# A change to a kernel

A Trainium2 kernel in raw Bass. Each change is traced through the code before it is run; then its result is given, and at the end why.

## The inputs

The reference program's inputs, by name, type and shape:

~~~text
x: float32 [8, 512, 512]
ctx_768: float32 [8, 512, 384]
L0_xattn_Wv: float32 [256, 512]
L0_xattn_bv: float32 [256]
L0_xattn_Wt: float32 [256, 384]
L0_xattn_bt: float32 [256]
L0_ffn_w1: float32 [2048, 512]
L0_ffn_conv_w: float32 [2048, 1, 3]
L0_ffn_conv_b: float32 [2048]
L0_ffn_w2: float32 [512, 2048]
L1_xattn_w_q: float32 [512, 512]
L1_xattn_b_q: float32 [512]
L1_xattn_w_k: float32 [384, 512]
L1_xattn_b_k: float32 [512]
L1_xattn_w_v: float32 [384, 512]
L1_xattn_b_v: float32 [512]
L1_xattn_w_o: float32 [512, 512]
L1_xattn_b_o: float32 [512]
L1_ffn_W_r: float32 [512, 512]
L1_ffn_W_k: float32 [512, 512]
L1_ffn_W_v: float32 [512, 512]
L1_ffn_mu_r: float32 [512]
L1_ffn_mu_k: float32 [512]
~~~

## The kernel

This version passes the check below. Parts that the changes do not touch are left out, as marked.

~~~python
from contextlib import ExitStack
import numpy as np
import concourse.bass as bass
from concourse import mybir
F32 = mybir.dt.float32
F16 = mybir.dt.float16
BF16 = mybir.dt.bfloat16
ALU = mybir.AluOpType
ACT = mybir.ActivationFunctionType
AX = mybir.AxisListType
P = 128
B, S, D = 8, 512, 512
DC, H0, F = 384, 256, 2048
NH, DH = 16, 32
TT = S // P
KD, KC, KH, KF = D // P, DC // P, H0 // P, F // P
NG = 4
# ... lines 18 to 20 left out
WS = 64.0
# ... lines 22 to 24 left out
    def __init__(self, sem, per, by=1, credited=None):
        self.sem, self.per, self.by = sem, per, by
# ... lines 27 to 30 left out
    def wait(self, eng, b, k):
        n = self.count(b, k)
        if isinstance(n, int) and n <= 1:
            return
        eng.wait_ge(self.sem, n)
        if not isinstance(n, int) and eng.engine in (mybir.EngineType.Pool, mybir.EngineType.DVE, mybir.EngineType.SP):
            eng.nop(nofuse=True)
def program(nc, x_d, ctx_d, wv_d, bv_d, wt_d, bt_d, w1_d, cw_d, cb_d, w2_d,
            wq_d, bq_d, wk_d, bk_d, wvv_d, bvv_d, wo_d, bo_d, wr_d, wkk_d, wvo_d, mur_d, muk_d, out_d):
    with ExitStack() as ctx:
        X = ctx.enter_context(nc.sbuf_tensor("X", [P, B * TT * D], F32))
        ident = ctx.enter_context(nc.sbuf_tensor("ident", [P, P], F32))
        ones = ctx.enter_context(nc.sbuf_tensor("ones", [P, P], F32))
        mhalf = ctx.enter_context(nc.sbuf_tensor("mhalf", [P, TT], F32))
        banks = [ctx.enter_context(nc.psum_tensor(f"bank{i}", [P, 512], F32)) for i in range(8)]
        def tile(b, q):
            return X[:, bass.ds(b * (TT * D) + q * D, D)]
# ... lines 48 to 61 left out
def norm_tools(env, a, sem, tally, load=None, parts=False):
# ... lines 63 to 66 left out
    def stats(e, b, q):
        if load is not None and q == 0:
            load.wait(e, b, 1)
        e.bn_stats(st[:, q, :], tile(b, q)).then_inc(s_st.sem, 1)
    def moments(e, b):
        for q in range(TT):
            s_st.wait(e, b, q + 1)
            e.bn_aggr(mv[:, q, :], st[:, q, :]).then_inc(s_mv.sem, 1)
    def normalise(e, b, tiles=range(TT)):
        if 0 in tiles:
            s_rstd.wait(e, b, 1)
            s_T.wait(e, b, 0)
        for q in tiles:
            e.tensor_scalar(z[:, q, :], tile(b, q), mv[:, q, 0:1], rstd[:, q:q + 1],
                            ALU.subtract, ALU.mult).then_inc(s_z.sem, 1)
# ... lines 82 to 86 left out
    def pool(e, b):
        s_mv.wait(e, b, TT)
        s_z.wait(e, b, 0)
        e.tensor_scalar(ve[:, :], mv[:, :, 1], EPS_LN, None, ALU.add).then_inc(s_ve.sem, 1)
        s_ve.wait(e, b, 1)
        e.tensor_tensor(rstd[:, :], ve[:, :], env["mhalf"][:, :], ALU.pow).then_inc(s_rstd.sem, 1)
    def chunk(e, b, c, bank, src=None):
        for q in range(TT):
            last = e.transpose(bank[:, q * P:(q + 1) * P], (src or z)[:, q, c * P:(c + 1) * P], env["ident"][:, :])
        last.then_inc(s_T.sem, 1)
# ... lines 97 to 104 left out
def load_split(items, s_raw, s_hi, s_lo):
# ... lines 106 to 108 left out
    def scalar(e, which=range(len(items))):
        for n in which:
            src, stage, hi, lo = items[n]
            e.wait_ge(s_raw[n], 16)
            e.activation(hi, stage, ACT.Copy, scale=WS).then_inc(s_hi, 1)
    def vector(e, which=range(len(items))):
        for n in which:
            src, stage, hi, lo = items[n]
            e.wait_ge(s_hi, n + 1)
            e.scalar_tensor_tensor(lo, stage, WS, hi, ALU.mult, ALU.subtract).then_inc(s_lo, 1)
# ... lines 119 to 122 left out
def cosine_attention(env, x_d, ctx_d, wv_d, bv_d, wt_d, bt_d, raw, w1_d, w2_d):
    nc, X, tile, banks, ident, ones = (env[k] for k in ("nc", "X", "tile", "banks", "ident", "ones"))
    with ExitStack() as ctx:
        sb = lambda n, shape, dt=F32: ctx.enter_context(nc.sbuf_tensor("a_" + n, shape, dt))
        sem = lambda n: ctx.enter_context(nc.semaphore("a_" + n))
        a = dict(st=sb("st", [P, TT, 6]), mv=sb("mv", [P, TT, 2]), ve=sb("ve", [P, TT]), rstd=sb("rstd", [P, TT]),
                 z=sb("z", [P, TT, D]))
        zh, zl = sb("zh", [P, KD, S], F16), sb("zl", [P, KD, S], F16)
        cf, ch, cl = sb("cf", [P, KC, S]), sb("ch", [P, KC, S], F16), sb("cl", [P, KC, S], F16)
        wvh, wvl = sb("wvh", [P, KD * H0], F16), sb("wvl", [P, KD * H0], F16)
        wth, wtl = sb("wth", [P, KC * H0], F16), sb("wtl", [P, KC * H0], F16)
        bias = sb("bias", [P, 2 * KH])
# ... lines 135 to 143 left out
        s_hi, s_lo, s_bias, s_const, s_ws = (sem(n) for n in ("hi", "lo", "bias", "const", "ws"))
        s_raw, s_next = [sem(f"raw{i}") for i in range(2)], [sem(f"next{i}") for i in range(2)]
        s_zh, s_zl = tally("zh", KD), tally("zl", KD)
# ... lines 147 to 152 left out
        stats, moments, normalise, ln_p, chunk, ln_t, s_T, s_z, s_rstd = norm_tools(env, a, sem, tally, s_x, parts=True)
# ... lines 154 to 161 left out
        def _(e):
# ... lines 163 to 166 left out
            e.dma_start(bias[:, 0:KH], bv_d).then_inc(s_bias, 16)
            e.dma_start(bias[:, KH:2 * KH], bt_d).then_inc(s_bias, 16)
# ... lines 169 to 177 left out
        def _(e):
# ... lines 179 to 184 left out
            def context(b):
                s_ch.wait(e, b, 1)
                e.tensor_tensor(cl[:, :, :], cf[:, :, :], ch[:, :, :], ALU.subtract).then_inc(s_cl.sem, 1)
            def split(b):
                s_dot.wait(e, b, 0)
                for i, m in enumerate(order):
                    s_ph.wait(e, b, i + 1)
                    e.tensor_tensor(pl[:, m, :], pf[:, m, :], ph[:, m, :], ALU.subtract).then_inc(s_pl.sem, 1)
            def add(b):
                for q in range(TT):
                    s_y.wait(e, b, q + 1)
                    e.tensor_tensor(tile(b, q), tile(b, q), y[:, q % 2, :], ALU.add).then_inc(s_add.sem, 1)
# ... lines 197 to 207 left out
        def _(e):
            def high(b, c):
                s_proj.wait(e, b, 0)
                s_T.wait(e, b, c + 1)
                e.activation(zh[:, c, :], T[c % 2][:, :], ACT.Copy).then_inc(s_zh.sem, 1)
            def project(b):
# ... lines 214 to 216 left out
                for i, m in enumerate(order):
# ... lines 218 to 221 left out
                    e.activation(ph[:, m, :], pf[:, m, :], ACT.Copy).then_inc(s_ph.sem, 1)
            def context(b):
                s_cf.wait(e, b, 1)
                s_proj.wait(e, b, KH - 2 * KH)
                e.activation(ch[:, :, :], cf[:, :, :], ACT.Copy).then_inc(s_ch.sem, 1)
# ... lines 227 to 255 left out
        def _(e):
            def low(b, c):
                s_zh.wait(e, b, c + 1)
                e.tensor_tensor(zl[:, c, :], T[c % 2][:, :], zh[:, c, :], ALU.subtract).then_inc(s_zl.sem, 1)
            def square(b, chunks):
                s_norm.wait(e, b, 0)
                for i in chunks:
                    m = order[i]
                    s_pf.wait(e, b, i + 1)
                    e.tensor_tensor(sq[:, m, :], pf[:, m, :], pf[:, m, :], ALU.mult).then_inc(s_sq.sem, 1)
# ... lines 266 to 271 left out
            def reciprocals(b):
                s_w.wait(e, b, 0)
                s_root.wait(e, b, 1)
                e.reciprocal(rt[:, :], nt[:, :]).then_inc(s_rec.sem, 1)
                s_root.wait(e, b, 2)
                e.reciprocal(rv[:, :], nv[:, :]).then_inc(s_rec.sem, 1)
# ... lines 278 to 282 left out
            def weigh(b, q):
# ... lines 284 to 286 left out
                e.tensor_tensor(y[:, q % 2, :], DB[q][:, :], w[:, q % 2, :], ALU.mult).then_inc(s_y.sem, 1)
# ... lines 288 to 322 left out
        def _(e):
            e.wait_ge(s_const, 4)
            def project(b):
                s_y.wait(e, b, 0)
                for i, m in enumerate(order):
# ... lines 328 to 330 left out
                    if i == KH:
                        s_zl.wait(e, b, KD)
                    s_pf.wait(e, b, max(i - 1, 0))
                    k, wh, wl, ih, il = (KD, wvh, wvl, zh, zl) if v else (KC, wth, wtl, ch, cl)
                    for c in range(k):
                        cols = slice(c * H0 + (m % KH) * P, c * H0 + (m % KH + 1) * P)
# ... lines 337 to 353 left out
            def dots(b, q):
                s_pl.wait(e, b, 2 * KH)
                s_y.wait(e, b, 0)
                for m in range(KH):
                    rows = slice(q * P, (q + 1) * P)
# ... lines 359 to 362 left out
            def transposed(b, c):
                s_z.wait(e, b, TT)
                s_zl.wait(e, b, max(c - 1, 0))
                chunk(e, b, c, T[c % 2])
# ... lines 367 to 382 left out
def ternary_ffn(env, raw, w1_d, cw_d, cb_d, w2_d):
    nc, X, tile, banks, ident, ones = (env[k] for k in ("nc", "X", "tile", "banks", "ident", "ones"))
    with ExitStack() as ctx:
        sb = lambda n, shape, dt=F32: ctx.enter_context(nc.sbuf_tensor("f_" + n, shape, dt))
        sem = lambda n: ctx.enter_context(nc.semaphore("f_" + n))
# ... lines 388 to 392 left out
        zh, zl = sb("zh", [P, KD, S], F16), sb("zl", [P, KD, S], F16)
# ... lines 394 to 412 left out
        s_zh, s_zl = tally("zh", KD), tally("zl", KD)
# ... lines 414 to 424 left out
        s_o, s_res = tally("o", TT), tally("res", TT)
        stats, moments, normalise, ln_p, chunk, ln_t, s_T, s_z, s_rstd = norm_tools(env, a, sem, tally, parts=True)
# ... lines 427 to 439 left out
        def _(e):
            e.memset(nround[:, :], -ROUND).then_inc(s_c, 1)
            e.memset(round_c[:, :], ROUND).then_inc(s_c, 1)
            def scaled(b, j):
                if j == 0:
                    s_s2b.wait(e, b, 1)
                e.tensor_tensor(g(j), g(j), s2b[:, :], ALU.mult).then_inc(s_u.sem, 1)
            def tap(b, j):
# ... lines 448 to 450 left out
                e.tensor_tensor(o, o, t[:, j % NTP, 0:S - 1], ALU.add).then_inc(s_c3.sem, 1)
# ... lines 452 to 466 left out
        def _(e):
            def high(b, c):
                s_h.wait(e, b, 0)
                s_T.wait(e, b, c + 1)
                e.activation(zh[:, c, :], T[c % 2][:, :], ACT.Copy).then_inc(s_zh.sem, 1)
            def middle(b, j):
                s_g.wait(e, b, max(j - NY + 1, 0))
                s_h.wait(e, b, j + 1)
                e.activation(y[:, j % NY, :], HB[j % NHB][:, :], ACT.Identity, bias=cb[:, j:j + 1],
                             scale=cwm[:, 3 * j + 1:3 * j + 2]).then_inc(s_y.sem, 1)
            def late(b, j):
                s_c3.wait(e, b, j + 1 - NTP)
                e.activation(t[:, j % NTP, 0:S - 1], HB[j % NHB][:, 1:S], ACT.Copy,
                             scale=cwm[:, 3 * j + 2:3 * j + 3]).then_inc(s_t.sem, 1)
# ... lines 481 to 488 left out
            def raised(b, j):
                s_u.wait(e, b, j + 1)
                e.activation(g(j), g(j), ACT.Identity, bias=round_c[:, 0:1]).then_inc(s_up.sem, 1)
            def whole(b, j):
# ... lines 493 to 495 left out
                e.activation(gq[:, j, :], g(j), ACT.Identity, bias=nround[:, 0:1]).then_inc(s_ga.sem, 1)
# ... lines 497 to 500 left out
            def step(b, first, ahead):
# ... lines 502 to 520 left out
                e.activation(s2b[:, :], AB[:, :], ACT.Copy).then_inc(s_s2b.sem, 1)
# ... lines 522 to 526 left out
            for n, (r, q) in enumerate(((w1raw, w1q), (w2raw, w2q))):
                for i in range(KD):
                    e.wait_ge(s_wt, 2 * (KD * n + i + 1))
                    last = e.activation(q[:, i * F:(i + 1) * F], r[:, i * F:(i + 1) * F], ACT.Identity,
                                        bias=nround[:, 0:1])
# ... lines 532 to 540 left out
        def _(e):
            def weights():
# ... lines 543 to 545 left out
                e.tensor_scalar(wm[:, :], AB[:, 0:2], 1.0 / (F * D), 1e-5, ALU.mult, ALU.max).then_inc(s_wm, 1)
                e.wait_ge(s_wm, 1)
                e.reciprocal(wr[:, :], wm[:, :]).then_inc(s_wm, 1)
                e.wait_ge(s_wm, 2)
                e.wait_ge(s_wd, 32)
                e.tensor_scalar(cwm[:, :], cw[:, :], wm[:, 0:1], None, ALU.mult).then_inc(s_wm, 2)
                for n, r in enumerate((w1raw, w2raw)):
                    for i in range(KD):
                        part = r[:, i * F:(i + 1) * F]
                        e.tensor_scalar(part, part, wr[:, n:n + 1], 1.0, ALU.mult, ALU.min).then_inc(s_wt, 1)
                        e.wait_ge(s_wt, 2 * (KD * n + i) + 1)
                        e.tensor_scalar(part, part, -1.0, ROUND, ALU.max, ALU.add).then_inc(s_wt, 1)
            def token_scales(b):
# ... lines 559 to 563 left out
                e.reciprocal(s1[:, :], am[:, :]).then_inc(s_am.sem, 1)
                e.tensor_scalar(rs1[:, :], am[:, :], 1.0 / 127.0, None, ALU.mult)
                s_am.wait(e, b, 3)
                e.tensor_scalar(s1[:, :], s1[:, :], 127.0, None, ALU.mult).then_inc(s_am.sem, 1)
# ... lines 568 to 572 left out
            def low(b, c):
                s_zh.wait(e, b, c + 1)
                e.tensor_tensor(zl[:, c, :], T[c % 2][:, :], zh[:, c, :], ALU.subtract).then_inc(s_zl.sem, 1)
# ... lines 576 to 581 left out
            def taps(b, j):
# ... lines 583 to 585 left out
                e.scalar_tensor_tensor(o[:, 1:S], h[:, 0:S - 1], cwm[:, 3 * j:3 * j + 1], o[:, 1:S],
                                       ALU.mult, ALU.add).then_inc(s_c1.sem, 1)
# ... lines 588 to 601 left out
            def scales(b):
# ... lines 603 to 608 left out
                e.reciprocal(s2[:, :], am2[:, :]).then_inc(s_am2.sem, 1)
                s_am2.wait(e, b, 3)
                e.tensor_scalar(s2[:, :], s2[:, :], 127.0, None, ALU.mult).then_inc(s_am2.sem, 1)
# ... lines 612 to 616 left out
            def residual(b, q):
                s_rs2.wait(e, b, 1)
                s_o.wait(e, b, q + 1)
                e.scalar_tensor_tensor(tile(b, q), OB[q % 2][:, :], rs2[:, q:q + 1], tile(b, q),
                                       ALU.mult, ALU.add).then_inc(s_res.sem, 1)
            def back(b):
                s_am2.wait(e, b, 2)
                s_res.wait(e, b, 0)
# ... lines 625 to 676 left out
            for j in range(SHARED, KF):
                e.tensor_tensor(g(j), g(j), s2b[:, :], ALU.mult).then_inc(s_end, 1)
            s_o.wait(e, B - 1, 0)
            for n, j in enumerate(range(SHARED, KF)):
                e.wait_ge(s_end, n + 1)
                e.tensor_scalar(gq[:, j, :], g(j), ROUND, ROUND, ALU.add, ALU.subtract).then_inc(s_ends, 1)
# ... lines 683 to 685 left out
            for q in range(TT):
                residual(B - 1, q)
        @block.tensor
        def _(e):
            def taken(b, n):
                s_c1.wait(e, b, n)
            def linear1(b):
                s_zl.wait(e, b, KD)
                for j in range(KF):
                    taken(b, max(j + 1 - NHB, 0))
                    for c in range(KD):
                        cols = slice(c * F + j * P, c * F + (j + 1) * P)
                        e.matmul(HB[j % NHB][:, :], w1q[:, cols], zh[:, c, :], start=(c == 0), stop=False)
                        last = e.matmul(HB[j % NHB][:, :], w1q[:, cols], zl[:, c, :], start=False, stop=(c == KD - 1))
# ... lines 700 to 709 left out
            def linear2(b, q, tail=False):
# ... lines 711 to 715 left out
                s_res.wait(e, b, max(q - 1, 0))
# ... lines 717 to 720 left out
            def transposed(b, c):
                s_r2.wait(e, b, TT)
                if c < 2:
                    taken(b - 1, KF - 1 + c)
                else:
                    s_zl.wait(e, b, c - 1)
                chunk(e, b, c, T[c % 2])
            def step(b, first, ahead):
# ... lines 729 to 732 left out
                if not first:
# ... lines 734 to 737 left out
                if not first:
                    linear2(b - 1, 1)
                maxima(b)
                if not first:
                    linear2(b - 1, 2)
                spread(b)
                if not first:
# ... lines 745 to 747 left out
            ln_t(e, 0, T, s_zl, s_r2)
            e.wait_ge(s_wq, 1)
            steps(step, e)
            for q in range(TT):
                linear2(B - 1, q, True)
def softmax_attention(env, ctx_d, wq_d, bq_d, wk_d, bk_d, wv_d, bv_d, wo_d, bo_d):
    nc, X, tile, banks, ident, ones = (env[k] for k in ("nc", "X", "tile", "banks", "ident", "ones"))
# ... lines 755 to 773 stand in the diff
        credited = []
        tally = lambda n, per, by=1: Tally(sem(n), per, by, credited)
        z = sb("z", [P, TT, D])
        a = dict(st=sb("st", [P, TT, 6]), mv=sb("mv", [P, TT, 2]), ve=sb("ve", [P, TT]), rstd=sb("rstd", [P, TT]),
                 z=z)
        zh, zl = sb("zh", [P, KD, S], F16), sb("zl", [P, KD, S], F16)
        cf, ch, cl = sb("cf", [P, KC, S]), sb("ch", [P, KC, S], F16), sb("cl", [P, KC, S], F16)
        wh, wl = {}, {}
        for n, k in (("q", KD), ("k", KC), ("v", KC), ("o", KD)):
            wh[n], wl[n] = sb(f"w{n}h", [P, k * D], F16), sb(f"w{n}l", [P, k * D], F16)
        bq, bk, bv, bo = sb("bq", [P, NG]), sb("bk", [P, NG]), sb("bv", [P, NG]), sb("bo", [P, D])
        qkf = sb("qkf", [P, S])
        qkh, qkl = sb("qkh", [P, 2, S], F16), sb("qkl", [P, 2, S], F16)
        QA, KA = sb("QA", [P, NG, 4, S], F16), sb("KA", [P, NG, 4, S], F16)
# ... lines 788 to 795 stand in the diff
        s_raw = [sem(f"raw{i}") for i in range(4)]
        s_cf = tally("cf", 1, 16)
        s_zh, s_zl, s_ch, s_cl = tally("zh", KD), tally("zl", KD), tally("ch", KC), tally("cl", 1)
        s_p, s_qkf, s_qkh, s_qkl = (tally(n, 2 * NG) for n in ("p", "qkf", "qkh", "qkl"))
        s_vp, s_V = tally("vp", NG), tally("V", NG)
        s_sh = [[tally(f"sh{n}{m}", NSH, 16) for n in "qk"] for m in range(NG)]
        s_mx, s_red = tally("mx", 16 * NG), tally("red", 16 * NG)
        s_mT, s_mrow = tally("mT", NG), tally("mrow", NG)
        s_md = [tally(f"md{m}", 1, 16) for m in range(NG)]
        s_sc, s_ex, s_pv = tally("sc", 16 * NG), tally("ex", 16 * NG), tally("pv", 16 * NG)
        s_sum, s_dn, s_av = tally("sum", 4 * NG), tally("dn", 8 * NG), tally("av", NG)
        s_rc, s_an = tally("rc", 4 * NG), tally("an", NG)
        s_ab, s_ah, s_al = (tally(n, NG) for n in ("ab", "ah", "al"))
        s_o, s_res, s_bo = tally("o", TT), tally("res", TT), tally("bo", TT)
        stats, moments, normalise, ln_p, chunk, ln_t, s_T, s_z, s_rstd = norm_tools(env, a, sem, tally, parts=True)
        qs, es = QA[:, :, :, :].rearrange("p m h s -> p (m h s)").bitcast(F32), E[:, :, :].rearrange("p u s -> p (u s)")
        ws, wa, wvec = load_split([(d.rearrange("(c p) n -> p c n", p=P), st[:, o:o + k * D], wh[n][:, :], wl[n][:, :])
                                   for n, k, d, st, o in (("q", KD, wq_d, qs, 0), ("k", KC, wk_d, qs, KD * D),
                                                          ("v", KC, wv_d, es, 0), ("o", KD, wo_d, es, KD * D))],
                                  s_raw, s_hi, s_lo)
        def group(b, m, ahead):
            return (b, m + ahead) if m + ahead < NG else (b + 1, m + ahead - NG)
        def steps(step, e):
            def batch(b, first, last):
                for m in range(NG):
                    step(b, m, first, last)
# ... lines 822 to 824 left out
        def what(b, m, first, last):
            return (None if last and m + 2 >= NG else group(b, m, 2),
                    None if last and m + 1 >= NG else group(b, m, 1),
                    (b, m - 1) if m else None if first else (b - 1, NG - 1))
# ... lines 829 to 831 left out
        def _(e):
            def context(b):
                s_cl.wait(e, b, 0)
                e.dma_start(cf[:, :, :], (ctx_d[bass.ds(b * DC, DC), :]).rearrange("(c p) s -> p c s", p=P))\
                    .then_inc(s_cf.sem, 16)
            def stack(b, m, w):
                if w == 0:
                    s_sc.wait(e, b, 16 * (m + 1) - 16 * NG)
# ... lines 840 to 847 left out
            def step(b, m, first, last):
                proj = what(b, m, first, last)[0]
                if m == 0 and not last:
                    context(b + 1)
                if proj:
                    stack(*proj, 0)
                    stack(*proj, 1)
            for dst, src in ((bq, bq_d), (bk, bk_d), (bv, bv_d), (bo, bo_d)):
                e.dma_start(dst[:, :], src).then_inc(s_b, 16)
            ws(e)
            context(0)
# ... lines 859 to 863 left out
        def _(e):
# ... lines 865 to 868 left out
            def context(b):
                s_ch.wait(e, b, KC)
                e.tensor_tensor(cl[:, :, :], cf[:, :, :], ch[:, :, :], ALU.subtract).then_inc(s_cl.sem, 1)
            def low(b, m, w):
                s_sh[(m - 1) % NG][w].wait(e, b, NSH if m else 0)
                s_qkh.wait(e, b, 2 * m + w + 1)
                e.tensor_tensor(qkl[:, w, :], qkf[:, :], qkh[:, w, :], ALU.subtract).then_inc(s_qkl.sem, 1)
            def summed(b, m, p, i):
                into, other = (E[:, s + 2 * i:s + 2 * i + 2, :] for s in SLOT[2 * p:2 * p + 2])
                s_pv.wait(e, b, 16 * m + 8 * p + 4)
                s_ex.wait(e, b, 16 * m + 8 * p + 4 + 2 * i + 2)
                e.tensor_tensor(into, into, other, ALU.add).then_inc(s_sum.sem, 1)
# ... lines 881 to 908 stand in the diff
                low(0, m, 0)
                low(0, m, 1)
            steps(step, e)
# ... lines 912 to 921 stand in the diff
                e.activation(ch[:, c, :], cf[:, c, :], ACT.Copy).then_inc(s_ch.sem, 1)
            def queries(b, m, w):
                s_qkl.wait(e, b, 2 * m + w)
                s_p.wait(e, b, 2 * m + w + 1)
                e.activation(qkf[:, :], (R6, R7)[w][:, :], ACT.Identity, bias=(bq, bk)[w][:, m:m + 1],
                             scale=1 / WS).then_inc(s_qkf.sem, 1)
                s_sh[(m - 1) % NG][w].wait(e, b, NSH if m else 0)
                s_qkf.wait(e, b, 2 * m + w + 1)
                e.activation(qkh[:, w, :], qkf[:, :], ACT.Copy).then_inc(s_qkh.sem, 1)
# ... lines 931 to 937 stand in the diff
                if k == 0:
                    s_dn.wait(e, b, 8 * m - 4)
                if k == 1:
                    s_sum.wait(e, b, 4 * m - 1 + h // 2)
                    s_pv.wait(e, b, 16 * m)
                if k == 2:
                    s_dn.wait(e, b, 8 * m)
                if k == 3:
                    s_sum.wait(e, b, 4 * m + 1 + h // 2)
                    s_pv.wait(e, b, 16 * m + 8)
                e.wait_ge(s_sc.sem, s_sc.count(b, 16 * m + u + 1))
# ... lines 949 to 963 stand in the diff
                e.activation(mrow[:, :], MX[0][0:4, :], ACT.Copy, scale=-1.0 / MS).then_inc(s_mrow.sem, 1)
                e.wait_ge(s_mrow.sem, s_mrow.count(b, m + 1))
                s_sc.wait(e, b, 16 * (m + 1) - 16 * NG)
# ... lines 967 to 994 stand in the diff
            e.wait_ge(s_c, 1)
            for m in range(2):
                queries(0, m, 0)
                queries(0, m, 1)
                values(0, m)
            rows(0, 0)
            steps(step, e)
            numerators(B - 1, NG - 1)
# ... lines 1003 to 1011 stand in the diff
                s_mT.wait(e, b, m)
# ... lines 1013 to 1029 stand in the diff
                if nxt:
                    for k in range(MAX_AHEAD):
                        maximum(*nxt, k)
# ... lines 1033 to 1040 stand in the diff
                        reciprocals(*div, RC_UNITS.index(u))
# ... lines 1042 to 1062 stand in the diff
            for i in range(4):
                reciprocals(B - 1, NG - 1, i)
            divide(B - 1, NG - 1)
            for q in range(TT):
                residual(B - 1, q)
        @block.tensor
        def _(e):
            reader = {}
            def take(i):
                t, b, k = reader[i]
                t.wait(e, b, k)
            def product(bank, wide_h, wide_l, tall_h, tall_l, c, n):
                e.matmul(bank, wide_h(c), tall_h(c), start=(c == 0), stop=False)
                e.matmul(bank, wide_h(c), tall_l(c), start=False, stop=False)
                return e.matmul(bank, wide_l(c), tall_h(c), start=False, stop=(c == n - 1))
            def queries(b, m, w, c):
                n, k, xh, xl = (("q", KD, zh, zl), ("k", KC, ch, cl))[w]
                if c == 0:
                    if m == 0:
                        (s_zl, s_cl)[w].wait(e, b, (KD, 1)[w])
                    if 6 + w in reader:
                        take(6 + w)
                    reader[6 + w] = (s_qkf, b, 2 * m + w + 1)
                cols = lambda x: lambda c: x[n][:, c * D + m * P:c * D + (m + 1) * P]
                last = product((R6, R7)[w][:, :], cols(wh), cols(wl), lambda c: xh[:, c, :], lambda c: xl[:, c, :], c, k)
# ... lines 1088 to 1100 stand in the diff
                h, q = divmod(k, TT)
                if k == 0:
                    e.wait_ge(s_sh[m][0].sem, s_sh[m][0].count(b, NSH))
                    e.wait_ge(s_sh[m][1].sem, s_sh[m][1].count(b, NSH))
                    s_mrow.wait(e, b, m)
                s_red.wait(e, b, 16 * m + k - 1)
                e.matmul(MX[k % 2][:, :], QA[0:MROW, m, h, q * P:(q + 1) * P], KA[0:MROW, m, h, :],
                         start=True, stop=True).then_inc(s_mx.sem, 1)
            def rows(b, m):
                e.wait_ge(s_red.sem, s_red.count(b, 16 * (m + 1)))
                for q in range(TT):
                    last = e.transpose(MX[0][0:4, q * P:(q + 1) * P], mx[:, q, :], ident[:, :])
                last.then_inc(s_mT.sem, 1)
# ... lines 1114 to 1118 left out
                e.matmul(SC[u % 2][:, :], KA[0:MROW + 1, m, h, t * P:(t + 1) * P], QA[0:MROW + 1, m, h, :],
                         start=True, stop=True).then_inc(s_sc.sem, 1)
            def attend(b, m, t):
                if t == 0:
                    s_av.wait(e, b, m)
                e.wait_ge(s_ex.sem, s_ex.count(b, 16 * m + 4 * t + 4))
                for h in range(4):
                    e.matmul(NUM[h * DH:(h + 1) * DH, :], V[:, m, t, h * DH:(h + 1) * DH], E[:, SLOT[t] + h, :],
# ... lines 1127 to 1154 stand in the diff
                proj, nxt, div = what(b, m, first, last)
                if m == 0:
                    reader[6], reader[7] = (s_V, b, 2), (s_qkf, b, 4)
                if proj:
                    for c in range(KD):
                        queries(*proj, 0, c)
                if nxt:
                    for k in range(MAX_AHEAD):
                        maximum(*nxt, k)
                if div:
# ... lines 1165 to 1180 stand in the diff
                    if u in PV_UNIT:
# ... lines 1182 to 1189 stand in the diff
                if c == 0:
                    s_z.wait(e, 0, TT)
                chunk(e, 0, c, (R7, R6)[c % 2])
            e.wait_ge(s_lo, 4)
            s_zl.wait(e, 0, KD)
            for m in range(2):
                for w, k in ((0, KD), (1, KC)):
# ... lines 1197 to 1200 left out
            for k in range(UNITS):
                maximum(0, 0, k)
            rows(0, 0)
            steps(step, e)
            attend(B - 1, NG - 1, TT - 1)
            denominators(B - 1, NG - 1, 1)
            for q in range(TT):
                for c in range(NG):
                    output(B - 1, q, c)
def channel_mix(env, wr_d, wkk_d, wvo_d, mur_d, muk_d, out_d):
    nc, X, tile, banks, ident = (env[k] for k in ("nc", "X", "tile", "banks", "ident"))
    with ExitStack() as ctx:
        sb = lambda n, shape, dt=F32: ctx.enter_context(nc.sbuf_tensor("m_" + n, shape, dt))
        sem = lambda n: ctx.enter_context(nc.semaphore("m_" + n))
# ... lines 1215 to 1226 left out
        wh = [sb(f"wh{i}", [P, KD * D], F16) for i in range(3)]
        wl = [sb(f"wl{i}", [P, KD * D], F16) for i in range(3)]
        T, KB, RB, VB = banks[0:2], banks[2:4], banks[4:6], banks[6:8]
# ... lines 1230 to 1237 left out
        ws, wa, wvec = load_split([(d.rearrange("(c p) n -> p c n", p=P), stage[:, i, :], wh[i][:, :], wl[i][:, :])
# ... lines 1239 to 1256 left out
        def _(e):
            e.memset(zf[:, :, 0:1], 0.0).then_inc(s_c, 1)
            e.wait_ge(s_mu, 32)
            e.tensor_scalar(omu[:, :], mu[:, :], -1.0, 1.0, ALU.mult, ALU.add).then_inc(s_c, 1)
            def mixed(b):
                for i in range(2 * KD):
                    s_xh.wait(e, b, i + 1)
                    e.tensor_tensor(xl[:, i, :], xf[:, i % 3, :], xh[:, i, :], ALU.subtract).then_inc(s_xl.sem, 1)
            def squared(b):
                s_vp.wait(e, b, 0)
                for m in range(KD):
                    s_kh.wait(e, b, m + 1)
                    e.tensor_tensor(kl[:, m, :], kk[:, m % 3, :], kh[:, m, :], ALU.subtract).then_inc(s_kl.sem, 1)
# ... lines 1270 to 1281 left out
        def _(e):
            def transposed(b):
                s_xf.wait(e, b, 0)
                for c in range(KD):
                    s_T.wait(e, b, c + 1)
                    e.activation(zf[:, c, 1:S + 1], T[c % 2][:, :], ACT.Copy).then_inc(s_zf.sem, 1)
            def mix(b, i):
# ... lines 1289 to 1294 left out
                if i:
# ... lines 1296 to 1300 left out
                    e.activation(xh[:, i - 1, :], xf[:, (i - 1) % 3, :], ACT.Copy).then_inc(s_xh.sem, 1)
            def keys(b):
                s_vp.wait(e, b, 0)
                for m in range(KD):
                    s_kk.wait(e, b, max(m - 1, 0))
                    s_kp.wait(e, b, m + 1)
                    e.activation(kf[:, m % 2, :], KB[m % 2][:, :], ACT.Relu, scale=1 / WS).then_inc(s_kf.sem, 1)
# ... lines 1308 to 1311 left out
                    e.activation(kh[:, m, :], kk[:, m % 3, :], ACT.Copy).then_inc(s_kh.sem, 1)
            def gate(b, q):
                s_y.wait(e, b, 0)
                s_rp.wait(e, b, q + 1)
                e.activation(r[:, q, :], RB[q % 2][:, :], ACT.Sigmoid, scale=1 / WS).then_inc(s_r.sem, 1)
# ... lines 1317 to 1337 left out
        def _(e):
            def mix(b, i):
# ... lines 1340 to 1342 left out
                e.scalar_tensor_tensor(xf[:, i % 3, :], zf[:, c, 1:S + 1], mu[:, i:i + 1], part[:, i % 2, :],
                                       ALU.mult, ALU.add).then_inc(s_xf.sem, 1)
# ... lines 1345 to 1350 left out
            def add(b, q):
                s_y.wait(e, b, q + 1)
                e.tensor_tensor(tile(b, q), tile(b, q), y[:, q % 2, :], ALU.add).then_inc(s_x.sem, 1)
# ... lines 1354 to 1374 left out
        def _(e):
            def product(bank, wide_h, wide_l, tall_h, tall_l, n):
                for c in range(n):
                    e.matmul(bank, wide_h(c), tall_h(c), start=(c == 0), stop=False)
                    e.matmul(bank, wide_h(c), tall_l(c), start=False, stop=False)
                    last = e.matmul(bank, wide_l(c), tall_h(c), start=False, stop=(c == n - 1))
                return last
            def keys(b):
                for m in range(KD):
# ... lines 1384 to 1386 left out
                    cols = lambda w: lambda c: w[:, c * D + m * P:c * D + (m + 1) * P]
                    product(KB[m % 2][:, :], cols(wh[0]), cols(wl[0]), lambda c: xh[:, c, :], lambda c: xl[:, c, :],
                            KD).then_inc(s_kp.sem, 1)
            def gates(b):
                for q in range(TT):
# ... lines 1392 to 1394 left out
                    rows = lambda x: lambda c: x[:, KD + c, q * P:(q + 1) * P]
                    product(RB[q % 2][:, :], rows(xh), rows(xl), lambda c: wh[1][:, c * D:(c + 1) * D],
                            lambda c: wl[1][:, c * D:(c + 1) * D], KD).then_inc(s_rp.sem, 1)
            def values(b):
                for q in range(TT):
# ... lines 1400 to 1402 left out
                    rows = lambda x: lambda c: x[:, c, q * P:(q + 1) * P]
                    product(VB[q % 2][:, :], rows(kh), rows(kl), lambda c: wh[2][:, c * D:(c + 1) * D],
                            lambda c: wl[2][:, c * D:(c + 1) * D], KD).then_inc(s_vp.sem, 1)
# ... lines 1406 to 1452 left out
~~~

## The check

Each version is built for the chip and then run in the instruction-level simulator with its race detector on. The run must end, and the outputs must be finite and agree with the reference within bounds. A version can fail by a data race, a semaphore race, a deadlock, NaN or inf, wrong values, a read of memory that it has not written, or a refusal by the build. The simulator fills memory that was never written with NaN and refuses most reads of bytes that still belong to an earlier tile. The race detector takes semaphore waits and drains, with what follows from them, as order. Queue order serves between TensorE's matmuls and transposes, except in the row-tile case below; on another engine it does not order a compute instruction's write after an earlier compute instruction's read, whatever the distance. It also counts as data races, when nothing orders them, two engines on one PSUM bank and 32-partition quadrant, reads included; two matmuls from different row tiles of one tiling mode into one bank and quadrant; and two Pool instructions in which different Q7 cores both read or both write the same 16 partitions, the cores being counted from each operand's start partition. A wait on an engine's compute instruction covers its earlier compute instructions. Most reads of SBUF or PSUM bytes last written under another tensor's name are refused, padding included.

## Change 1, to the kernel above

~~~diff
--- before.py
+++ after.py
@@ -755,19 +755,17 @@
     UNITS = 4 * TT
     NSH = 12
     SPARSE_K, SPARSE_V = (1, 3, 5), (7, 9, 11, 13)
-    K_UNITS = (SPARSE_K, (5, 6, 7), (5, 7, 9), SPARSE_K)
-    V_UNITS = (SPARSE_V, (9, 10, 11, 12), (10, 11, 12, 13), SPARSE_V)
-    MAX_AHEAD = 2
-    A_UNIT = (11, 15, 11, 11)
+    K_UNITS = (SPARSE_K, (0, 1, 2), (5, 7, 9), SPARSE_K)
+    V_UNITS = (SPARSE_V, (12, 13, 14, 15), (10, 11, 12, 13), SPARSE_V)
+    T_UNITS, STATS_UNIT = (4, 6, 8, 10), 10
+    OUTPUT = {1: ((0, 0),), 2: ((0, 1),), 3: ((0, 2), (0, 3)), 5: ((1, 0),), 6: ((1, 1),), 7: ((1, 2), (1, 3)),
+              9: ((2, 0),), 10: ((2, 1),), 11: ((2, 2), (2, 3)), 13: ((3, 0),), 14: ((3, 1),), 15: ((3, 2), (3, 3))}
+    RESIDUAL = {4: 0, 8: 1, 12: 2}
+    A_UNIT, A_LATE = 11, 1
     RC_UNITS, AN_UNIT = (3, 5, 7, 8), 9
     SLOT = (0, 4, 8, 4)
-    T_UNIT = 0
+    MAX_AHEAD = 2
     PV_UNIT, DN_UNIT, DN_LATE = (6, 10, 14), 14, 2
-    OUTPUT = {(0, 14): ((0, 0), (0, 1)), (0, 15): ((0, 2), (0, 3)),
-              (1, 5): ((1, 0),), (1, 6): ((1, 1),), (1, 7): ((1, 2),), (1, 8): ((1, 3),),
-              (1, 9): ((2, 0),), (1, 10): ((2, 1),), (1, 11): ((2, 2), (2, 3)),
-              (1, 13): ((3, 0),), (1, 14): ((3, 1),), (1, 15): ((3, 2), (3, 3))}
-    RESIDUAL = {(1, 0): 0, (1, 9): 1, (1, 12): 2}
     with ExitStack() as ctx:
         sb = lambda n, shape, dt=F32: ctx.enter_context(nc.sbuf_tensor("s_" + n, shape, dt))
         sem = lambda n: ctx.enter_context(nc.semaphore("s_" + n))
@@ -788,8 +786,7 @@
         V = sb("V", [P, NG, TT, 4 * DH])
         mx, mrow = sb("mx", [P, TT, 4]), sb("mrow", [4, S], F16)
         E = sb("E", [P, 12, S])
-        rden = sb("rden", [P, S])
-        AT = sb("AT", [P, S])
+        AT = sb("AT", [P, 2, S])
         ath, atl = sb("ath", [P, NG, S], F16), sb("atl", [P, NG, S], F16)
         SC, MX, NUM, DEN, R6, R7 = banks[0:2], banks[2:4], banks[4], banks[5], banks[6], banks[7]
         s_hi, s_lo, s_b, s_c = (sem(n) for n in ("hi", "lo", "b", "c"))
@@ -881,28 +878,28 @@
             def divided(b, m):
                 s_o.wait(e, b, 0)
                 s_ah.wait(e, b, m + 1)
-                e.tensor_tensor(atl[:, m, :], AT[:, :], ath[:, m, :], ALU.subtract).then_inc(s_al.sem, 1)
+                e.tensor_tensor(atl[:, m, :], AT[:, m % 2, :], ath[:, m, :], ALU.subtract).then_inc(s_al.sem, 1)
             def step(b, m, first, last):
                 proj, nxt, div = what(b, m, first, last)
+                if m == 2 and not last:
+                    context(b + 1)
                 if proj:
                     low(*proj, 0)
-                    if m != 1:
+                    if m != 2:
                         low(*proj, 1)
+                summed(b, m, 0, 0)
+                if m == 2:
+                    divided(b, 0)
+                summed(b, m, 0, 1)
+                if proj and m == 2:
+                    low(*proj, 1)
+                if div and m != 1:
+                    divided(*div)
+                e.tensor_tensor(tile(b, m), tile(b, m), bo[:, :], ALU.add).then_inc(s_bo.sem, 1)
+                summed(b, m, 1, 0)
+                summed(b, m, 1, 1)
                 if m == 0 and not last:
                     ln_p(e, b + 1)
-                summed(b, m, 0, 0)
-                if proj and m == 1:
-                    low(*proj, 1)
-                summed(b, m, 0, 1)
-                e.tensor_tensor(tile(b, m), tile(b, m), bo[:, :], ALU.add).then_inc(s_bo.sem, 1)
-                if div and m != 1:
-                    divided(*div)
-                summed(b, m, 1, 0)
-                summed(b, m, 1, 1)
-                if m == 1 and not last:
-                    context(b + 1)
-                if div and m == 1:
-                    divided(*div)
             context(0)
             e.wait_ge(s_b, 64)
             for m in range(2):
@@ -912,10 +909,10 @@
             divided(B - 1, NG - 1)
         @block.scalar
         def _(e):
-            def high(b, c):
+            def high(b, c, bank):
                 s_p.wait(e, b, -1)
                 s_T.wait(e, b, c + 1)
-                e.activation(zh[:, c, :], (R7, R6)[c % 2][:, :], ACT.Copy).then_inc(s_zh.sem, 1)
+                e.activation(zh[:, c, :], bank[:, :], ACT.Copy).then_inc(s_zh.sem, 1)
             def context(b, c):
                 s_cf.wait(e, b, 1)
                 s_vp.wait(e, b, 0)
@@ -931,7 +928,7 @@
             def values(b, m):
                 s_pv.wait(e, b, 16 * (m + 1) - 16 * NG)
                 s_vp.wait(e, b, m + 1)
-                e.activation(V[:, m, :, :], R6[:, :].rearrange("p (t d) -> p t d", t=TT), ACT.Copy, scale=1 / WS)\
+                e.activation(V[:, m, :, :], (R6, R7)[m == 3][:, :].rearrange("p (t d) -> p t d", t=TT), ACT.Copy, scale=1 / WS)\
                     .then_inc(s_V.sem, 1)
             def exponential(b, m, u):
                 k, h = divmod(u, 4)
@@ -949,15 +946,15 @@
                 e.activation(E[:, SLOT[k] + h, :], SC[u % 2][:, :], ACT.Exp, scale=1.0 / float(np.sqrt(DH)))\
                     .then_inc(s_ex.sem, 1)
             def numerators(b, m):
-                s_al.wait(e, b, m)
+                s_al.wait(e, b, m - 1)
                 e.wait_ge(s_pv.sem, s_pv.count(b, 16 * (m + 1)))
-                e.activation(AT[:, :], NUM[:, :], ACT.Copy).then_inc(s_av.sem, 1)
+                e.activation(AT[:, m % 2, :], NUM[:, :], ACT.Copy).then_inc(s_av.sem, 1)
             def divided(b, m):
                 e.wait_ge(s_an.sem, s_an.count(b, m + 1))
-                e.activation(AT[:, :], AT[:, :], ACT.Identity, bias=bv[:, m:m + 1]).then_inc(s_ab.sem, 1)
+                e.activation(AT[:, m % 2, :], AT[:, m % 2, :], ACT.Identity, bias=bv[:, m:m + 1]).then_inc(s_ab.sem, 1)
                 s_o.wait(e, b, 0)
                 s_ab.wait(e, b, m + 1)
-                e.activation(ath[:, m, :], AT[:, :], ACT.Copy).then_inc(s_ah.sem, 1)
+                e.activation(ath[:, m, :], AT[:, m % 2, :], ACT.Copy).then_inc(s_ah.sem, 1)
             def rows(b, m):
                 s_mT.wait(e, b, m + 1)
                 s_md[(m - 1) % NG].wait(e, b, 1 if m else 0)
@@ -967,28 +964,30 @@
                 e.dma_start(QA[MROW:MROW + 1, m, :, :], mrow[0:4, :]).then_inc(s_md[m].sem, 16)
             def step(b, m, first, last):
                 proj, nxt, div = what(b, m, first, last)
+                if m == 2 and not last:
+                    for c in range(KC):
+                        context(b + 1, c)
                 if proj:
                     queries(*proj, 0)
                 if div:
                     numerators(*div)
                 for u in range(UNITS):
+                    if u == UNITS - 1 and nxt:
+                        rows(*nxt)
                     exponential(b, m, u)
                     if proj and u == K_UNITS[m][-1] + 1:
                         queries(*proj, 1)
-                    if proj and u == V_UNITS[m][-1] + 1:
+                    if proj and u == min(V_UNITS[m][-1] + 1, UNITS - 1):
                         values(*proj)
-                    if m == 1 and not last:
-                        if T_UNIT <= u < T_UNIT + KD:
-                            high(b + 1, u - T_UNIT)
-                        if 0 < u - V_UNITS[m][-1] <= KC:
-                            context(b + 1, u - V_UNITS[m][-1] - 1)
-                    if div and u == A_UNIT[m]:
+                    if m == 2 and u == A_LATE:
+                        divided(b, 0)
+                    if div and m != 1 and u == A_UNIT:
                         divided(*div)
-                if nxt:
-                    rows(*nxt)
+                    if m == 1 and not last and u - 1 in T_UNITS:
+                        high(b + 1, T_UNITS.index(u - 1), R7)
             wa(e)
             for c in range(KD):
-                high(0, c)
+                high(0, c, (R7, R6)[c % 2])
             for c in range(KC):
                 context(0, c)
             e.wait_ge(s_b, 64)
@@ -1003,9 +1002,9 @@
             divided(B - 1, NG - 1)
         @block.vector
         def _(e):
-            def low(b, c):
+            def low(b, c, bank):
                 s_zh.wait(e, b, c + 1)
-                e.tensor_tensor(zl[:, c, :], (R7, R6)[c % 2][:, :], zh[:, c, :], ALU.subtract)\
+                e.tensor_tensor(zl[:, c, :], bank[:, :], zh[:, c, :], ALU.subtract)\
                     .then_inc(s_zl.sem, 1)
             def maximum(b, m, k):
                 h, q = divmod(k, TT)
@@ -1013,17 +1012,16 @@
                 s_mx.wait(e, b, 16 * m + k + 1)
                 e.tensor_reduce(mx[:, q, h:h + 1], MX[q % 2][:, :], AX.X, ALU.max).then_inc(s_red.sem, 1)
             def reciprocals(b, m, i):
-                s_an.wait(e, b, m)
                 s_dn.wait(e, b, 8 * (m + 1))
-                e.reciprocal(rden[:, i * P:(i + 1) * P], DEN[:, i * P:(i + 1) * P]).then_inc(s_rc.sem, 1)
+                e.reciprocal(DEN[:, i * P:(i + 1) * P], DEN[:, i * P:(i + 1) * P]).then_inc(s_rc.sem, 1)
             def divide(b, m):
                 s_av.wait(e, b, m + 1)
                 s_rc.wait(e, b, 4 * (m + 1))
-                e.tensor_tensor(AT[:, :], AT[:, :], rden[:, :], ALU.mult).then_inc(s_an.sem, 1)
+                e.tensor_tensor(AT[:, m % 2, :], AT[:, m % 2, :], DEN[:, :], ALU.mult).then_inc(s_an.sem, 1)
             def residual(b, q):
                 s_bo.wait(e, b, q + 1)
                 s_o.wait(e, b, q + 1)
-                e.scalar_tensor_tensor(tile(b, q), (R6, R7)[q != 1][:, :], 1 / WS, tile(b, q), ALU.mult, ALU.add)\
+                e.scalar_tensor_tensor(tile(b, q), R6[:, :], 1 / WS, tile(b, q), ALU.mult, ALU.add)\
                     .then_inc(s_res.sem, 1)
             def step(b, m, first, last):
                 proj, nxt, div = what(b, m, first, last)
@@ -1033,8 +1031,8 @@
                 if m == 2 and not first:
                     residual(b - 1, TT - 1)
                 for u in range(UNITS):
-                    if m == 1 and not first and (m, u) in RESIDUAL:
-                        residual(b - 1, RESIDUAL[m, u])
+                    if m == 1 and not first and u in RESIDUAL:
+                        residual(b - 1, RESIDUAL[u])
                     if nxt and u + MAX_AHEAD < UNITS:
                         maximum(*nxt, u + MAX_AHEAD)
                     if div and u in RC_UNITS:
@@ -1042,21 +1040,22 @@
                     if div and u == AN_UNIT:
                         divide(*div)
                     if m == 0 and not last:
+                        if STATS_UNIT <= u < STATS_UNIT + TT:
+                            stats(e, b + 1, u - STATS_UNIT)
+                        if u == STATS_UNIT + TT:
+                            moments(e, b + 1)
+                    if m == 1 and not last:
                         if u < TT:
-                            stats(e, b + 1, u)
-                        if u == TT - 1:
-                            moments(e, b + 1)
-                        if 11 <= u < 11 + TT:
-                            normalise(e, b + 1, (u - 11,))
-                    if m == 1 and not last and T_UNIT <= u < T_UNIT + KD:
-                        low(b + 1, u - T_UNIT)
+                            normalise(e, b + 1, (u,))
+                        if u - 1 in T_UNITS:
+                            low(b + 1, T_UNITS.index(u - 1), R7)
             for q in range(TT):
                 stats(e, 0, q)
             moments(e, 0)
             normalise(e, 0)
             wvec(e)
             for c in range(KD):
-                low(0, c)
+                low(0, c, (R7, R6)[c % 2])
             for k in range(UNITS):
                 maximum(0, 0, k)
             steps(step, e)
@@ -1088,13 +1087,14 @@
                 if c == k - 1:
                     last.then_inc(s_p.sem, 1)
             def values(b, m, t):
+                i = 6 + (m == 3)
                 if t == 0:
-                    take(6)
-                    reader[6] = (s_V, b, m + 1)
+                    take(i)
+                    reader[i] = (s_V, b, m + 1)
                 rows = lambda x: lambda c: x[:, c, t * P:(t + 1) * P]
                 cols = lambda x: lambda c: x["v"][:, c * D + m * P:c * D + (m + 1) * P]
                 for c in range(KC):
-                    last = product(R6[:, t * P:(t + 1) * P], rows(ch), rows(cl), cols(wh), cols(wl), c, KC)
+                    last = product(banks[i][:, t * P:(t + 1) * P], rows(ch), rows(cl), cols(wh), cols(wl), c, KC)
                 if t == TT - 1:
                     last.then_inc(s_vp.sem, 1)
             def maximum(b, m, k):
@@ -1127,28 +1127,26 @@
                              start=(t == 0), stop=(t == TT - 1)).then_inc(s_pv.sem, 1)
             def denominators(b, m, p):
                 if p == 0:
-                    s_rc.wait(e, b, 4 * m)
+                    s_an.wait(e, b, m)
                 e.wait_ge(s_sum.sem, s_sum.count(b, 4 * m + 2 * p + 2))
                 for h in range(4):
                     e.matmul(DEN[h * DH:(h + 1) * DH, :], ones[:, 0:DH], E[:, SLOT[2 * p] + h, :], start=(p == 0), stop=(p == 1))\
                         .then_inc(s_dn.sem, 1)
             def transposed(b, c):
-                i = 7 - c % 2
                 if c == 0:
                     s_z.wait(e, b, TT)
-                take(i)
-                chunk(e, b, c, banks[i])
-                reader[i] = (s_zl, b, c + 1)
+                take(7)
+                chunk(e, b, c, R7)
+                reader[7] = (s_zl, b, c + 1)
             def output(b, q, c):
-                i = 6 + (q != 1)
                 if c == 0:
                     if q == 0:
                         s_al.wait(e, b, NG)
-                    take(i)
-                    reader[i] = (s_res, b, q + 1)
+                    take(6)
+                    reader[6] = (s_res, b, q + 1)
                 rows = lambda x: lambda c: x[:, c, q * P:(q + 1) * P]
                 cols = lambda x: lambda c: x["o"][:, c * D:(c + 1) * D]
-                last = product(banks[i][:, :], rows(ath), rows(atl), cols(wh), cols(wl), c, NG)
+                last = product(R6[:, :], rows(ath), rows(atl), cols(wh), cols(wl), c, NG)
                 if c == NG - 1:
                     last.then_inc(s_o.sem, 1)
             def step(b, m, first, last):
@@ -1165,16 +1163,18 @@
                     attend(*div, TT - 1)
                 for u in range(UNITS):
                     score(b, m, u)
+                    if u == UNITS - 1 and nxt:
+                        rows(*nxt)
                     if nxt and u + MAX_AHEAD < UNITS:
                         maximum(*nxt, u + MAX_AHEAD)
                     if div and u == DN_LATE:
                         denominators(*div, 1)
-                    if m == 1 and not last and T_UNIT <= u < T_UNIT + KD:
-                        transposed(b + 1, u - T_UNIT)
+                    if m == 1 and not last and u in T_UNITS:
+                        transposed(b + 1, T_UNITS.index(u))
                     if proj and u in K_UNITS[m]:
                         queries(*proj, 1, K_UNITS[m].index(u))
-                    if not first:
-                        for q, c in OUTPUT.get((m, u), ()):
+                    if m == 1 and not first:
+                        for q, c in OUTPUT.get(u, ()):
                             output(b - 1, q, c)
                     if proj and u in V_UNITS[m]:
                         values(*proj, V_UNITS[m].index(u))
@@ -1182,8 +1182,6 @@
                         attend(b, m, PV_UNIT.index(u))
                     if u == DN_UNIT:
                         denominators(b, m, 0)
-                if nxt:
-                    rows(*nxt)
             for c in range(KD):
                 if c > 1:
                     s_zl.wait(e, 0, c - 1)
~~~

### Trace

1. The diff, in order.
   - Schedule tables: K_UNITS[1] becomes (0, 1, 2) and V_UNITS[1] (12..15). T_UNITS and STATS_UNIT are new. OUTPUT and RESIDUAL are keyed by unit, for m=1 only. A_UNIT is 11, with A_LATE=1.
   - Buffers: rden is dropped and AT becomes [P, 2, S].
   - Pool: `divided` reads AT[:, m % 2]. `context(b+1)` moves to m=2, `divided(b, 0)` to m=2, and `ln_p` to the end of m=0.
   - Scalar: `high` takes a bank, `values` reads R7 for m=3, AT is used by halves with `s_al.wait(e, b, m - 1)`, `rows` runs before unit 15, and `context` moves to m=2.
   - Vector: reciprocals run in place in DEN, `divide` reads DEN, and `residual` reads only R6. Stats are at m=0 units 10..13, normalise at m=1 units 0..3, low on R7.
   - TensorE: values(m=3) and all of `transposed` go to bank 7, all of `output` to bank 6. `denominators` waits on s_an, and `rows` runs inside unit 15.

2. AT halves. Does `numerators(b, m)` overwrite a half that is still read? It writes AT[m % 2], last used by group m-2. `s_al.wait(e, b, m - 1)` covers that group's Pool subtract, which follows s_ah, s_ab and s_an. For m=2 at step 3 this needs s_al(b,1), from Pool `divided(b, 0)` at step 2. For m=0 it needs group 2 of batch b-1. Closed by that wait.

3. DEN in place. Reciprocal has one PSUM input and an fp32 PSUM output, both legal for VectorE by the Trainium skill's PSUM page. `divide` has AT in SBUF and only DEN in PSUM, so the limit of one PSUM tensor input holds. Can TensorE start a new sum over DEN too early? `denominators` with p=0 waits `s_an.wait(e, b, m)`, which follows the previous divide, and divide waits for all four reciprocals. The reciprocals wait `s_dn.wait(e, b, 8 * (m + 1))`, so both sums are complete. Closed.

4. `rows` at unit 15. TensorE waits for s_red up to 16*(m+1). VectorE issues maximum 15 at u=13, so nothing later on VectorE is needed. Scalar waits s_mT before exponential 15, while TensorE has issued score 15 and then the transposes. The next `maximum` with k=0 waits s_mrow before it reuses MX[0]. No cycle here.

5. Does normalise at m=1 unit 0 stall on `ln_p`? It needs s_rstd, from Pool at the end of step 0, after `summed(b, 0, 1, 1)`. That wants s_ex at 16 and s_pv at 12, both produced in step 0 (exponential 15, attend at unit 14). Moments are at step 0 unit 14. TensorE's first transpose is at unit 4, after the four normalises. VectorE before normalise needs only maximum 2..5, issued by TensorE at units 0..3. It closes without a cycle.

6. Bank 7 in step m=1. Units 0..2 project keys (b,3), setting reader[7] = (s_qkf, b, 8). Scalar evacuates at u=3. `transposed(b+1, 0)` at unit 4 takes that entry. Transposes 1..3 at units 6, 8 and 10 take (s_zl, b+1, 1..3), met by VectorE low at u=5, 7, 9. `values(b, 3)` at unit 12 takes (s_zl, b+1, 4), met by low at u=11. `high(b+1)` waits s_p to -1, meaning the seventh projection of batch b, the last that reads zh. Closed.

7. The ch and cf move. Scalar `context(b+1)` at m=2 waits `s_vp.wait(e, b, 0)`, so all four value products of batch b are done, the last at step 1 unit 15. Pool subtracts after s_ch, and key projection of (b+1,0) starts at unit 5 with a wait on s_cl. Closed.

8. Bank 6 in step m=1, b not first. `queries(b, 3, 0)` sets (s_qkf, b, 7). `output(b-1, 0)` at unit 1 takes it and sets (s_res, b-1, 1). Output 1 at unit 5 takes that value, met by RESIDUAL {4: 0} on VectorE. Output 2 at unit 9 takes 2, met at u=8; output 3 at unit 13 takes 3, met at u=12, and sets `reader[6] = (s_res, b, q + 1)` = (s_res, b-1, 4). `values(b, 3)` uses i = 6 + (m == 3) = 7, so it leaves reader[6] alone.

9. Who meets (s_res, b-1, 4), and does TensorE ask for it too early? At step m=2, with b neither first nor last, proj = (b+1, 0), nxt = (b, 3). TensorE order in `step` is:
   - `if proj: for c in range(KD): queries(*proj, 0, c)`
   - `if nxt: for k in range(MAX_AHEAD): maximum(*nxt, k)`

   In `queries` with c=0, `if 6 + w in reader: take(6 + w)` waits for s_res(b-1, 4). TensorE stops there before maximum(b, 3, 0).

10. VectorE order in step m=2 is:
    - `if nxt: for k in range(MAX_AHEAD): maximum(*nxt, k)`
    - `if m == 2 and not first: residual(b - 1, TT - 1)`

    The maxima come first. The hunk header at old line 1033 begins with the residual condition, and the printed `if nxt` lines stand directly before it. VectorE's maximum(b, 3, 0) runs `s_mx.wait(e, b, 16 * m + k + 1)` = 49 in batch b. The increment for 49 comes from TensorE's maximum(b, 3, 0), which stands behind the blocked query.

11. Real numbers for b=1. By the end of step 1, batch 0 has residuals 0, 1 and 2, so s_res is one short of its fourth increment. Residual 3 appears nowhere in RESIDUAL {4: 0, 8: 1, 12: 2} and is issued only in step 2. TensorE waits for the fourth; VectorE waits for s_mx 49 before issuing it. Could another queue supply either? Inside this block s_res is incremented only in `residual` on VectorE, s_mx only in `maximum` on TensorE. The cycle is closed.

12. Did the old bank choice avoid this? Old `output` used i = 6 + (q != 1), so q=3 used bank 7. Old `values(b, 3)` left reader[6] = (s_V, b, 4), filled by Scalar. Bank 7 was next asked for at unit 5 of step 2, after the first maxima had been issued. Moving q=3 to bank 6 puts its residual on the path of the first query of step 2.

13. Weighing. Batch 0 is first, so it has no outputs and passes step 2. Batch 1 is neither first nor last, so its step 2 stops TensorE and VectorE against each other on every schedule. No earlier race was found in AT, DEN, MX, bank 7 or ch. The forecast is a deadlock: TensorE on s_res for batch b-1, VectorE on s_mx for group (b, 3).

Verdict before the run: it deadlocks (chance of passing: 3 in 100).

### Result

The version deadlocked.

~~~text
DeadlockException: Deadlock detected!
simulate(): machine quiescent with 30 timeline(s) still parked — deadlock:
  core 0 I-4548: parked on SemWait { wait: SyncWait { sync_type: semaphore, id: 187, ant_name: Some("s_qkh"), wait_mode: sem_ge_reg, wait_value: None, wait_reg: Some("SP_tmp_4545") }, receive_overhead_ns: 0 }
  core 0 I-4960: parked on SemWait { wait: SyncWait { sync_type: semaphore, id: 187, ant_name: Some("s_qkh"), wait_mode: sem_ge_reg, wait_value: None, wait_reg: Some("Pool_tmp_4957") }, receive_overhead_ns: 8 }
  core 0 I-5906: parked on SemWait { wait: SyncWait { sync_type: semaphore, id: 185, ant_name: Some("s_p"), wait_mode: sem_ge_reg, wait_value: None, wait_reg: Some("Activation_tmp_5903") }, receive_overhead_ns: 8 }
  core 0 I-7238: parked on SemWait { wait: SyncWait { sync_type: semaphore, id: 199, ant_name: Some("s_mx"), wait_mode: sem_ge_reg, wait_value: None, wait_reg: Some("DVE_tmp_7235") }, receive_overhead_ns: 11 }
  core 0 I-9163: parked on SemWait { wait: SyncWait { sync_type: semaphore, id: 219, ant_name: Some("s_res"), wait_mode: sem_ge_reg, wait_value: None, wait_reg: Some("PE_tmp_8909") }, receive_overhead_ns: 29 }
[cut]
~~~

## Trying a fix

Steps 9 to 11 found it: PE I-9163 parked on `s_res` is the first query of step 2, DVE I-7238 parked on `s_mx` is its maximum. Activation (`s_p`), SP and Pool (`s_qkh`) wait behind the blocked query. The residual must precede those maxima.

~~~diff
--- before.py
+++ after.py
@@ -1026,9 +1026,9 @@
             def step(b, m, first, last):
                 proj, nxt, div = what(b, m, first, last)
+                if m == 2 and not first:
+                    residual(b - 1, TT - 1)
                 if nxt:
                     for k in range(MAX_AHEAD):
                         maximum(*nxt, k)
-                if m == 2 and not first:
-                    residual(b - 1, TT - 1)
                 for u in range(UNITS):
                     if m == 1 and not first and u in RESIDUAL:
~~~

Residual 3 needs `s_o` at four, which TensorE raises at step 1 unit 15, before the blocked query; the `s_red` count that `rows` wants there was reached earlier on VectorE. So the fourth `s_res` arrives, then the query and maxima follow. Counts and buffers stay the same. The remaining risk is a second fault hidden behind the stop, such as a race around the in-place DEN or the AT halves, though their printed waits appear sufficient. Chance of passing: 87 in 100.

The patched version passed the check.

The run confirms the deadlock's cause and cure; the patched version was not run on a chip. The bank choices stay. What is given up is that VectorE's first two maxima of step m=2 no longer precede the last residual and its wait on `s_o`. That SP waits behind the blocked query is likely: its `s_qkh` wait lies in left-out lines of `stack`. The try's "must" is too strong: by the printed lines, TensorE issuing the first two maxima of (b, 3) before that query would break this cycle too, though that was not run.

## Why change 1 failed

An engine's queue is in order, so a wait holds back everything that the engine would issue later; two queues whose heads each wait for work behind the other's head never move. A chip would hang too: the Trainium skill's page on debugging hangs names unsatisfiable semaphore waits as a cause.

The trace in hindsight. The forecast was right, by the true cause; steps 9 to 11 decided it.

Step 5 is false where it says VectorE before normalise "needs only maximum 2..5". The head maxima 0 and 1 also come first, and at u=3 `reciprocals(*div, 0)` precedes the last normalise, with a wait on `s_dn` at 8. TensorE issues that sum at `DN_LATE` = 2, so no cycle follows.

The patched version keeps the AT halves, the in-place reciprocal in DEN and bank 7 for transposes, and passes; this settles those doubts for the simulator only.

To carry over. When a change moves the use of a buffer, such as a PSUM bank, so that a new claim waits for another reader, follow that claim: check that the reader's release is not queued behind a wait that depends, directly or through other engines, on work that the claiming engine issues only after the claim.
